# A change to a kernel

A Trainium2 kernel in Tile for eight cores. Each change is traced through the code before it is run; then its result is given, and at the end why.

## The inputs

From the reference program:

~~~python
kernel_name = 'mk_adaln_d1_jaxref_r8_9622e4'
~~~

The reference program's inputs, by name, type and shape, before any split over the cores:

~~~text
L0_attn_input: bfloat16 [8, 512, 128]
L0_attn_qkv: bfloat16 [128, 3, 16, 64]
L0_attn_q_bias: bfloat16 [16, 64]
L0_attn_positional: bfloat16 [32, 16, 64]
L0_attn_out_kernel: bfloat16 [1024, 128]
L0_attn_out_bias: bfloat16 [128]
L0_ffn_Wg: bfloat16 [128, 16]
L0_ffn_bg: bfloat16 [16]
L0_ffn_W1: bfloat16 [16, 128, 512]
L0_ffn_b1: bfloat16 [16, 512]
L0_ffn_W2: bfloat16 [16, 512, 128]
L0_ffn_b2: bfloat16 [16, 128]
L0_c: bfloat16 [8, 128]
L0_wmod: bfloat16 [128, 768]
~~~

## The kernel

This version passes the check below.

~~~python
import contextlib
import numpy as np
import ml_dtypes
import concourse.bass as bass
import concourse.tile as tile
from concourse import mybir
from concourse.kernels.custom_comms.operand import DstId, remote_transfer
from concourse.libnrt import PhysicalAddress, get_dma_mask_from_physical, logical_to_physical_core_id
BF = mybir.dt.bfloat16
F16 = mybir.dt.float16
F32 = mybir.dt.float32
I32 = mybir.dt.int32
ALU = mybir.AluOpType
AF = mybir.ActivationFunctionType
AX = mybir.AxisListType
S, D, NH, HS, NF = 512, 128, 16, 64, 32
NE, HID, CAP = 16, 512, 256
NT = 4
SLOT = 32
NOV = 15
NSLOT = 1024
QS = float((3.0 * D * HS * NH) ** -0.25)
OS = float((NH * HS * D) ** -0.25)
KAPPA = float(np.sqrt(2.0) * NF ** -0.5 * HS ** -0.5)
MAGIC = 12582912.0
OFF = [0, 512, 896, 1152]
UNITS = [[0], [1], [2, 3]]
def input_shard_spec():
    b = ("core_a", "core_b", "hbm")
    return {"L0_attn_input": (b, None, None), "L0_c": (b, None)}
def _tables():
    pos = np.arange(S, dtype=np.float64)[:, None]
    idx = np.arange(NF)[None, :]
    ang = pos * 1250 ** (-(idx // 2 * 2) / NF)
    sn, cs = np.sin(ang).T, np.cos(ang).T
    even = (np.arange(NF) % 2 == 0)[:, None]
    key = np.where(even, sn, cs)
    t1 = np.where(even, -cs, cs) * (KAPPA * QS)
    t2 = sn * (KAPPA * QS)
    one = np.ones((64, S))
    ta = np.concatenate([one, t1, t2])
    tb = np.concatenate([t1, t2, one])
    swap = np.zeros((128, 32))
    swap[np.arange(32), np.arange(32) ^ 1] = 1
    small = np.concatenate([np.eye(128), swap, np.triu(np.ones((128, 128)), 1)], axis=1)
    bf = ml_dtypes.bfloat16
    return small.astype(bf), np.concatenate([ta, tb], axis=1).astype(bf), np.concatenate([key, key]).astype(bf)
def kernel(tc, ins, outs):
    nc = tc.nc
    V, A, G, T, SY = nc.vector, nc.scalar, nc.gpsimd, nc.tensor, nc.sync
    out = outs[0]
    pid = G.partition_id()
    tabs = _tables()
    smalld = nc.inline_tensor(tabs[0], name="tsmall")
    rotd = nc.inline_tensor(tabs[1], name="trot")
    keyd = nc.inline_tensor(tabs[2], name="tkey")
    with (
        tc.tile_pool(name="sb", bufs=1) as sb,
        tc.tile_pool(name="wk", bufs=2) as wk,
        contextlib.ExitStack() as stack,
    ):
        ps = stack.enter_context(tc.tile_pool(name="ps", bufs=1, space=bass.MemoryType.PSUM))
        def pS():
            return ps.tile([128, 2, 512], F32, name="pS", tag="S", bufs=2)
        def pSb():
            return ps.tile([128, 512], BF, name="pSb", tag="S", bufs=2)
        def pO(shape=(128, 512), dt=F32):
            return ps.tile(list(shape), dt, name="pO", tag="O", bufs=1)
        def pT(dt=F32, n=512):
            return ps.tile([128, n], dt, name="pT", tag="T", bufs=3)
        def tl(shape, dt, name):
            return sb.tile(shape, dt, name=name)
        warm = tl([128, 512], BF, "warm")
        V.memset(warm[:], 1.0)
        ones = warm[:, 0:128]
        scr = tl([128, 1], F32, "scr")
        A.activation(scr[:], warm[:, 0:1], AF.Exp)
        x = tl([128, NT, D], BF, "x")
        SY.dma_start(out=x[:], in_=ins["L0_attn_input"][0].rearrange("(t p) d -> p t d", p=128))
        cT = tl([128, 1], BF, "cT")
        A.dma_start(out=cT[:], in_=ins["L0_c"][:, :].rearrange("o d -> d o"))
        tab = tl([128, 288], BF, "tab")
        SY.dma_start(out=tab[:], in_=smalld[:, :])
        wmod = tl([128, 768], BF, "wmod")
        A.dma_start(out=wmod[:], in_=ins["L0_wmod"][:, :])
        qkv = tl([128, 3, 1024], BF, "qkv")
        def ldqkv(i):
            SY.dma_start(out=qkv[:, i, :], in_=ins["L0_attn_qkv"][:, i].rearrange("d n h -> d (n h)"))
        ldqkv(0)
        posn = tl([32, 1024], BF, "posn")
        A.dma_start(out=posn[:], in_=ins["L0_attn_positional"][:, :, :].rearrange("f n h -> f (n h)"))
        qbr = tl([8, 128], BF, "qbr")
        A.dma_start(out=qbr[:], in_=ins["L0_attn_q_bias"][:, :].rearrange("(g a) h -> g (a h)", a=2))
        ldqkv(1)
        rot = tl([128, 2, 512], BF, "rot")
        SY.dma_start(out=rot[:].rearrange("p a b -> p (a b)"), in_=rotd[:, :])
        NK = 3
        KA = [tl([128, 512], BF, f"KA{s}") for s in range(NK)]
        KB = [tl([128, 512], BF, f"KB{s}") for s in range(NK)]
        for s in range(NK):
            SY.dma_start(out=KA[s][64:128, :], in_=keyd[:, :])
            SY.dma_start(out=KB[s][0:64, :], in_=keyd[:, :])
            if s == 0:
                ldqkv(2)
        xr = tl([128, NT, D], BF, "xr")
        ob = tl([128, D], BF, "ob")
        wo = tl([128, 8, D], BF, "wo")
        wg = tl([128, NE], BF, "wg")
        bg = tl([1, NE], BF, "bg")
        b1 = tl([128, HID], BF, "b1")
        G.memset(b1[:], 0.0)
        b2 = tl([NE, D], BF, "b2")
        w1 = tl([128, NE, 512], BF, "w1")
        w2 = tl([128, NE, 4, D], BF, "w2")
        def ldlate(g):
            if g == 0:
                SY.dma_start(out=ob[:], in_=ins["L0_attn_out_bias"][:].unsqueeze(0).to_broadcast([128, D]))
                SY.dma_start(out=wo[:], in_=ins["L0_attn_out_kernel"][:, :].rearrange("(g p) d -> p g d", p=128))
            elif g == 1:
                SY.dma_start(out=xr[:], in_=ins["L0_attn_input"][0].rearrange("(p t) d -> p t d", t=NT))
                SY.dma_start(out=wg[:], in_=ins["L0_ffn_Wg"][:, :])
                SY.dma_start(out=bg[:], in_=ins["L0_ffn_bg"][:].unsqueeze(0))
            elif g == 2:
                for k in range(4):
                    SY.dma_start(out=b1[32 * k:32 * k + NE, :], in_=ins["L0_ffn_b1"][:, :])
                SY.dma_start(out=b2[:], in_=ins["L0_ffn_b2"][:, :])
        def ldw(i):
            e0 = (i % 4) * 4
            if i < 4:
                SY.dma_start(out=w1[:, e0:e0 + 4, :], in_=ins["L0_ffn_W1"][e0:e0 + 4].rearrange("e d h -> d e h"))
            else:
                SY.dma_start(out=w2[:, e0:e0 + 4].rearrange("p e a b -> p e (a b)"), in_=ins["L0_ffn_W2"][e0:e0 + 4].rearrange("e (p c) d -> p e (c d)", c=4))
        ident = tab[:, 0:128]
        swap = tab[:, 128:160]
        triS = tab[:, 160:288]
        V1 = tl([128, NT, NH, 65], BF, "V1")
        G.memset(V1[:, :, :, 64:65], 1.0)
        onesf = tl([128, 16], F32, "onesf")
        G.memset(onesf[:], 1.0)
        half = tl([128, NT], F32, "half")
        G.memset(half[:], -0.5)
        fb = tl([1, 1], F32, "fb")
        G.memset(fb[:], 255.5)
        ioi = tl([128, NSLOT], I32, "ioi")
        G.iota(ioi[:], pattern=[[1, NSLOT]], base=0, channel_multiplier=0)
        pidi = tl([128, 8], I32, "pidi")
        G.iota(pidi[:], pattern=[[128, 8]], base=0, channel_multiplier=1)
        def moments(src, nm, mid=None, rs=None, fill=None):
            st = wk.tile([128, NT, 6], F32, name="st" + nm, tag="lnst")
            mv = wk.tile([128, NT, 2], F32, name="mv" + nm, tag="lnmv")
            if rs is None:
                rs = tl([128, NT], F32, "rs" + nm)
            ve = wk.tile([128, NT], F32, name="ve" + nm, tag="lnve")
            def stat(t):
                V.bn_stats(st[:, t, :], src(t))
            def aggr(t):
                V.bn_aggr(mv[:, t, :], st[:, t, :])
            def power(h):
                c = slice(2 * h, 2 * h + 2)
                V.tensor_scalar(ve[:, c], mv[:, c, 1], 1e-5, None, op0=ALU.add)
                G.tensor_tensor(rs[:, c], ve[:, c], half[:, c], op=ALU.pow)
            stat(0)
            stat(1)
            if mid is not None:
                mid()
            stat(2)
            aggr(0)
            aggr(1)
            stat(3)
            power(0)
            if fill is not None:
                fill()
            aggr(2)
            aggr(3)
            power(1)
            return mv, rs
        ET = mybir.EngineType
        man = tc.manual_schedule(engines={ET.PE, ET.Activation, ET.DVE, ET.Pool, ET.SP})
        man.__enter__()
        pw0 = pS()
        for _ in range(7):
            T.matmul(pw0[:, 0, :], lhsT=ones, rhs=warm[:], start=True, stop=True)
        th = tl([128, 1], F32, "th")
        A.activation(th[:], cT[:], AF.Tanh, scale=0.5)
        xh = tl([128, NT, D], BF, "xh")
        pidmi = tl([128, 1], I32, "pidmi")
        sl = tl([128, 1], F32, "sl")
        sil = tl([128, 1], BF, "sil")
        def silu():
            V.tensor_scalar(sl[:], th[:], 1.0, 0.5, op0=ALU.add, op1=ALU.mult)
            V.tensor_tensor(sil[:], sl[:], cT[:], op=ALU.mult)
        mva, rsa = moments(lambda t: x[:, t, :], "a", fill=silu)
        pm = pT()
        for k in range(6):
            T.matmul(pm[:, k:k + 1], lhsT=wmod[:, k * 128:(k + 1) * 128], rhs=sil[:], start=True, stop=True)
        modc = tl([128, 6], F32, "modc")
        ca1 = tl([128, 2], F32, "ca1")
        def xhat(t):
            V.tensor_scalar(xh[:, t, :], x[:, t, :], mva[:, t, 0:1], rsa[:, t:t + 1], op0=ALU.subtract, op1=ALU.mult)
        V.tensor_scalar(pidmi[:], pidi[:, 0:1], 31, None, op0=ALU.bitwise_and)
        xhat(0)
        xhat(1)
        V.tensor_copy(modc[:], pm[:, 0:6])
        xhat(2)
        xhat(3)
        V.tensor_scalar(ca1[:, 0:1], modc[:, 1:2], 1.0, None, op0=ALU.add)
        V.tensor_scalar(ca1[:, 1:2], modc[:, 4:5], 1.0, None, op0=ALU.add)
        WQ = [tl([128, 8, 128], BF, f"WQ{ab}") for ab in range(2)]
        wqv = qkv[:, 0, :].rearrange("p (g a c) -> p g a c", a=2, c=64)
        G.tensor_copy(WQ[0][:, :, 0:64], wqv[:, :, 0, :])
        G.tensor_copy(WQ[1][:, :, 64:128], wqv[:, :, 1, :])
        iof = tl([128, NSLOT], F16, "iof")
        io16 = tl([128, 16], F32, "io16")
        rev16 = tl([128, 16], F32, "rev16")
        e32 = tl([128, 16], F32, "e32")
        e32m = tl([128, 16], F32, "e32m")
        pidf = tl([128, 8], F32, "pidf")
        E = tl([128, NSLOT], BF, "E")
        lmask = tl([128, 16], F32, "lmask")
        identh = tl([128, 128], F16, "identh")
        ctx = tl([128, 16], F32, "ctx")
        sbc = tl([128, 1], BF, "sbc")
        cvec = tl([128, 16], F32, "cvec")
        pidm = tl([128, 1], F32, "pidm")
        rmask = tl([128, 8], F32, "rmask")
        G.tensor_copy(iof[:, 0:512], ioi[:, 0:512])
        G.tensor_copy(iof[:, 512:1024], ioi[:, 512:1024])
        G.tensor_copy(io16[:], ioi[:, 0:16])
        G.tensor_scalar(rev16[:], io16[:], -1.0, 16.0, op0=ALU.mult, op1=ALU.add)
        G.tensor_scalar(e32[:], io16[:], 32.0, -1.0, op0=ALU.mult, op1=ALU.add)
        G.tensor_scalar(e32m[:], io16[:], 32.0, -480.0, op0=ALU.mult, op1=ALU.add)
        G.tensor_copy(pidf[:], pidi[:])
        G.tensor_copy(pidm[:], pidmi[:])
        G.tensor_scalar(E[:, 0:512].rearrange("p (a b) -> p a b", b=SLOT), io16[:].unsqueeze(2).to_broadcast([128, 16, SLOT]), pidm[:, 0:1], None, op0=ALU.is_equal)
        G.memset(lmask[:, 0:8], 1.0)
        G.memset(lmask[:, 8:16], 0.0)
        G.tensor_copy(rmask[:], lmask[:, bass.ds(8 - pid, 8)])
        G.memset(ctx[:, 0:1], 0.0)
        ptq = pO((128, 1024), BF)
        wqT = tl([128, 8, 128], BF, "wqT")
        for g in range(8):
            T.transpose(ptq[:, g * 128:(g + 1) * 128], qkv[:, 0, g * 128:(g + 1) * 128], ident)
        A.copy(wqT[:, 0:4, :].rearrange("p a b -> p (a b)"), ptq[:, 0:512])
        ptp = pT(BF, 512)
        for g in range(8):
            T.transpose(ptp[:, g * 64:g * 64 + 32], posn[:, g * 128:(g + 1) * 128], ident[0:32, 0:32])
            T.transpose(ptp[:, g * 64 + 32:g * 64 + 64], posn[:, g * 128:(g + 1) * 128], swap[0:32, :])
        posT = tl([128, 8, 64], BF, "posT")
        A.copy(posT[:].rearrange("p a b -> p (a b)"), ptp[:])
        ptr = pT(BF, 512)
        for t in range(NT):
            T.transpose(ptr[:, t * 128:(t + 1) * 128], xh[:, t, :], ident)
        V.tensor_copy(wqT[:, 4:8, :].rearrange("p a b -> p (a b)"), ptq[:, 512:1024])
        hT = tl([128, S], BF, "hT")
        V.tensor_scalar(hT[:], ptr[:], ca1[:, 0:1], modc[:, 0:1], op0=ALU.mult, op1=ALU.add)
        pw = [pS(), pS()]
        for ab in range(2):
            r = slice(ab * 64, ab * 64 + 64)
            for g in range(8):
                T.matmul(pw[ab][:, 0, g * 64:(g + 1) * 64], lhsT=wqT[r, g, :], rhs=posT[r, g, :], start=True, stop=True)
        pqb = pT(BF, 512)
        T.transpose(pqb[:, 0:8], qbr[:], ident[0:8, 0:8])
        qbc = tl([128, 8], BF, "qbc")
        V.tensor_copy(qbc[:], pqb[:, 0:8])
        A.copy(WQ[0][:, :, 64:128], pw[0][:, 0, :].rearrange("p (g c) -> p g c", g=8))
        V.tensor_copy(WQ[1][:, :, 0:64], pw[1][:, 0, :].rearrange("p (g c) -> p g c", g=8))
        bc = tl([128, 2, 8], F32, "bc")
        def qbias():
            V.tensor_scalar(bc[0:64, 0, :], qbc[0:64, :], 1.0 / QS, None, op0=ALU.mult)
            V.tensor_scalar(bc[64:128, 1, :], qbc[64:128, :], 1.0 / QS, None, op0=ALU.mult)
            pcb = pO()
            for g in range(8):
                T.matmul(pcb[64:128, g:g + 1], lhsT=posT[0:64, g, :], rhs=qbc[0:64, g:g + 1], start=True, stop=True)
                T.matmul(pcb[0:64, 8 + g:9 + g], lhsT=posT[64:128, g, :], rhs=qbc[64:128, g:g + 1], start=True, stop=True)
            V.tensor_scalar(bc[64:128, 0, :], pcb[64:128, 0:8], 1.0 / QS, None, op0=ALU.mult)
            V.tensor_scalar(bc[0:64, 1, :], pcb[0:64, 8:16], 1.0 / QS, None, op0=ALU.mult)
        KSC = QS * QS / 8.0
        def proj_v(t, hf, eng):
            pv_ = pT()
            T.matmul(pv_[:], lhsT=hT[:, t * 128:(t + 1) * 128], rhs=qkv[:, 2, hf * 512:(hf + 1) * 512], start=True, stop=True)
            eng(V1[:, t, hf * 8:(hf + 1) * 8, 0:64], pv_[:].rearrange("p (n h) -> p n h", h=64))
        def proj_q1(g, ab):
            pq = pT()
            T.matmul(pq[:], lhsT=WQ[ab][:, g, :], rhs=hT[:], start=True, stop=True)
            q = wk.tile([128, S], BF, name=f"Q{ab}", tag=f"Q{ab}", bufs=2)
            V.scalar_tensor_tensor(q[:], pq[:], bc[:, ab, g:g + 1], rot[:, ab, :], op0=ALU.add, op1=ALU.mult)
            return q
        def proj_k(g, direct):
            s = g % NK
            pk = pT()
            T.matmul(pk[:], lhsT=qkv[:, 1, g * 128:(g + 1) * 128], rhs=hT[:], start=True, stop=True)
            if direct:
                A.mul(KA[s][0:64, :], pk[0:64, :], KSC)
                A.mul(KB[s][64:128, :], pk[64:128, :], KSC)
            else:
                k2 = wk.tile([128, S], BF, name="k2", tag="k2", bufs=2)
                A.mul(k2[:], pk[:], KSC)
                SY.dma_start(out=KA[s][0:64, :], in_=k2[0:64, :])
                SY.dma_start(out=KB[s][64:128, :], in_=k2[64:128, :])
        oT = tl([128, 8, S], BF, "oT")
        rinv = tl([128, 8, NT, 2], F32, "rinv")
        def newPT():
            return wk.tile([128, 2, 1280], BF, name="PT", tag="PT", bufs=2)
        def score_unit(g, Q, PT, u, negm=None):
            K = (KA[g % NK], KB[g % NK])
            sp = pS()
            n = 0
            for j in u:
                w = S - 128 * j
                for ab in range(2):
                    T.matmul(sp[:, ab, n:n + w], lhsT=K[ab][:, j * 128:(j + 1) * 128], rhs=Q[ab][:, j * 128:S], start=True, stop=negm is None)
                    if negm is not None:
                        T.matmul(sp[:, ab, n:n + w], lhsT=ident[0:2, ab:ab + 1].to_broadcast([2, 128]), rhs=negm[:, j * 128:S], start=False, stop=True)
                n += w
            o0 = OFF[u[0]]
            A.activation(PT[:, :, o0:o0 + n], sp[:, :, 0:n], AF.Exp)
            for j in u:
                blk = PT[:, :, OFF[j]:OFF[j] + 128]
                G.affine_select(blk, blk, pattern=[[0, 2], [1, 128]], compare_op=ALU.is_ge, fill=0.0, base=0, channel_multiplier=-1)
        def newON():
            return wk.tile([128, NT, 128], BF, name="oN", tag="oN", bufs=2)
        def pv_half(g, PT, oN, b, tag="O"):
            o = ps.tile([128, 2, 2, 65], F32, name="pv", tag=tag, bufs=2 if tag == "S" else 1)
            for ii in range(2):
                i = 2 * b + ii
                for ab in range(2):
                    for j in range(i + 1):
                        c0 = OFF[j] + (i - j) * 128
                        T.matmul(o[:, ii, ab, :], lhsT=PT[:, ab, c0:c0 + 128], rhs=V1[:, j, 2 * g + ab, :], start=(j == 0), stop=(j == i))
            norm_half(rinv[:, g, 2 * b:2 * b + 2, :], o, oN, b)
        def norm_half(ri, o, oN, b):
            V.reciprocal(ri, o[:, :, :, 64])
            dst = oN[:, 2 * b:2 * b + 2, :].rearrange("p i (a h) -> p i a h", a=2)
            V.tensor_tensor(dst, o[:, :, :, 0:64], ri.unsqueeze(3).to_broadcast([128, 2, 2, 64]), op=ALU.mult)
        def transp(g, oN, engs):
            pt = pT(BF, 512)
            n = len(engs)
            for h in range(n):
                i0, i1 = h * NT // n, (h + 1) * NT // n
                for i in range(i0, i1):
                    T.transpose(pt[:, i * 128:(i + 1) * 128], oN[:, i, :], ident)
                dst = oT[:, g, i0 * 128:i1 * 128]
                engs[h](dst, pt[:, i0 * 128:i1 * 128])
        def gates_a():
            pg = pT()
            for i, k in enumerate((2, 5)):
                T.matmul(pg[:, i * 128:(i + 1) * 128], lhsT=sil[:].to_broadcast([128, 128]), rhs=wmod[:, k * 128:(k + 1) * 128], start=True, stop=True)
            A.copy(graw[:], pg[:, 0:256])
        graw = tl([128, 256], F32, "graw")
        gsg = tl([128, 256], F32, "gsg")
        gmag = tl([128, 256], F32, "gmag")
        gab = tl([128, 2, 128], F32, "gab")
        wos = tl([128, 8, D], BF, "wos")
        gas = tl([128, D], F32, "gas")
        gob = tl([128, D], F32, "gob")
        gobh = tl([128, D], BF, "gobh")
        gb2 = tl([33, D], BF, "gb2")
        G.memset(gb2[:], 0.0)
        gsteps = [
            lambda: G.tensor_scalar(gsg[:], graw[:], 0.0, 2.0, op0=ALU.is_ge, op1=ALU.mult),
            lambda: G.tensor_scalar(gsg[:], gsg[:], -1.0, None, op0=ALU.add),
            lambda: G.tensor_tensor(gmag[:], graw[:], gsg[:], op=ALU.mult),
            lambda: G.tensor_scalar(gmag[:], gmag[:], 0.25, None, op0=ALU.max),
            lambda: G.tensor_tensor(gab[:].rearrange("p a b -> p (a b)"), gmag[:], gsg[:], op=ALU.mult),
            lambda: G.tensor_scalar(gas[:], gab[:, 0, :], QS * OS, None, op0=ALU.mult),
            lambda: G.tensor_tensor(wos[:, 0:4], wo[:, 0:4], gas[:].unsqueeze(1).to_broadcast([128, 4, D]), op=ALU.mult),
            lambda: G.tensor_tensor(wos[:, 4:8], wo[:, 4:8], gas[:].unsqueeze(1).to_broadcast([128, 4, D]), op=ALU.mult),
            lambda: G.tensor_tensor(gob[:], gab[:, 0, :], ob[:], op=ALU.mult),
            lambda: G.tensor_copy(gobh[:], gob[:]),
            lambda: (G.tensor_copy(gb2[0:1, :], gob[0:1, :]), G.tensor_tensor(gb2[32:33, :], gob[32:33, :], gobh[32:33, :], op=ALU.subtract)),
            lambda: G.tensor_copy(sbc[:], modc[:, 3:4]),
            lambda: G.tensor_copy(identh[:], ident),
            lambda: G.tensor_scalar(wgs[:], wg[:], ca1[:, 1:2], None, op0=ALU.mult),
            lambda: G.tensor_copy(wgsb[:], wgs[:]),
        ]
        wgs = tl([128, NE], F32, "wgs")
        wgsb = tl([128, NE], BF, "wgsb")
        wgc = tl([128, NE], BF, "wgc")
        def router_consts():
            pcv = pT()
            T.matmul(pcv[:, 0:16], lhsT=sbc[:].to_broadcast([128, 128]), rhs=wg[:], start=True, stop=False, skip_group_check=True)
            T.matmul(pcv[:, 0:16], lhsT=ones[0:1, :], rhs=bg[:], start=False, stop=True, skip_group_check=True)
            T.matmul(pcv[:, 16:32], lhsT=ones, rhs=wgsb[:], start=False, stop=True, skip_group_check=True)
            V.tensor_copy(cvec[:], pcv[:, 0:16])
            V.scalar_tensor_tensor(wgc[:], pcv[:, 16:32], -1.0 / D, wgs[:], op0=ALU.mult, op1=ALU.add)
        def gstep(n):
            for _ in range(n):
                if gsteps:
                    gsteps.pop(0)()
        proj_k(0, True)
        qbias()
        Qn = [proj_q1(0, 0), proj_q1(0, 1)]
        proj_k(1, False)
        PTs, oNs = {}, {}
        for g in range(7):
            Q = Qn
            Qn = [None, None]
            PTs[g] = newPT()
            score_unit(g, Q, PTs[g], UNITS[0])
            gstep(g > 1)
            if g >= 1:
                oNs[g - 1] = newON()
                pv_half(g - 1, PTs[g - 1], oNs[g - 1], 0)
            if g < 7:
                Qn[0] = proj_q1(g + 1, 0)
            if g >= 2:
                transp(g - 2, oNs[g - 2], [V.tensor_copy])
            elif g == 0:
                proj_v(0, 0, V.tensor_copy)
            score_unit(g, Q, PTs[g], UNITS[1])
            gstep(g > 1)
            if g < 7:
                Qn[1] = proj_q1(g + 1, 1)
            score_unit(g, Q, PTs[g], UNITS[2])
            if g >= 1:
                pv_half(g - 1, PTs[g - 1], oNs[g - 1], 1)
            if g == 0:
                proj_v(1, 0, A.copy)
            if g < 6:
                proj_k(g + 2, False)
            if g == 0:
                proj_v(2, 0, V.tensor_copy)
                proj_v(3, 0, A.copy)
            if 1 <= g < 5:
                proj_v(g - 1, 1, A.copy if g % 2 == 0 else V.tensor_copy)
            if g == 1:
                gates_a()
            if g == 6:
                router_consts()
            gstep(g > 0)
            if g:
                ldw(g - 1)
            ldlate(g)
        def residual(hs=(0, 1)):
            for h in hs:
                T.matmul(py[h][:, 0:256], lhsT=ident, rhs=xr[:, 2 * h:2 * h + 2, :].rearrange("p a b -> p (a b)"), start=True, stop=False, skip_group_check=True)
                T.matmul(py[h][:, 0:256].rearrange("p (a b) -> p a b", b=D), lhsT=ones[0:33, :], rhs=gb2[:].unsqueeze(1).to_broadcast([33, 2, D]), start=False, stop=False, skip_group_check=True)
        def pyt(t):
            return py[t // 2][:, (t % 2) * 128:(t % 2 + 1) * 128]
        def outproj(lhs, w, last=False):
            for t in range(NT):
                T.matmul(pyt(t), lhsT=lhs.rearrange("p (q t) -> p t q", t=NT)[:, t, :], rhs=w, start=False, stop=last, skip_group_check=True)
        def oproj(g):
            outproj(oT[:, g, :], wos[:, g, :], g == 7)
        x1 = tl([128, NT, D], F32, "x1")
        xh2 = tl([128, NT, D], BF, "xh2")
        PTs[7] = newPT()
        score_unit(7, Qn, PTs[7], UNITS[0])
        gstep(30)
        oNs[6] = newON()
        pv_half(6, PTs[6], oNs[6], 0)
        score_unit(7, Qn, PTs[7], UNITS[1])
        transp(5, oNs[5], [V.tensor_copy])
        py = [pT(), pT()]
        residual((0,))
        score_unit(7, Qn, PTs[7], UNITS[2])
        residual((1,))
        allx = [tl([128, 8, 2, D], BF, f"allx{k}") for k in range(2)]
        for k in range(2):
            A.mul(allx[k][:].rearrange("p (a r) t d -> p a (r t d)", a=4), warm[:].unsqueeze(1).to_broadcast([128, 4, 512]), 0.0)
        pv_half(6, PTs[6], oNs[6], 1)
        ldw(6)
        ldw(7)
        oNs[7] = newON()
        pv_half(7, PTs[7], oNs[7], 0, "S")
        oproj(0)
        transp(6, oNs[6], [V.tensor_copy])
        oproj(1)
        pv_half(7, PTs[7], oNs[7], 1, "S")
        def transp7(h):
            pt = pSb()
            for i in range(2 * h, 2 * h + 2):
                T.transpose(pt[:, i * 128:(i + 1) * 128], oNs[7][:, i, :], ident)
            V.tensor_copy(oT[:, 7, h * 256:(h + 1) * 256], pt[:, h * 256:(h + 1) * 256])
        for g in range(2, 6):
            oproj(g)
        transp7(0)
        transp7(1)
        oproj(6)
        rv = rinv[:].rearrange("p a b c -> p (a b c)")
        ok1 = tl([128, 64], F32, "ok1")
        G.tensor_scalar(ok1[:], rv, 1e-30, None, op0=ALU.is_ge)
        ok2 = tl([128, 64], F32, "ok2")
        G.tensor_scalar(ok2[:], rv, 1e25, None, op0=ALU.is_le)
        ok = tl([128, 64], BF, "ok")
        G.tensor_tensor(ok[:], ok1[:], ok2[:], op=ALU.mult)
        pf = pO()
        T.matmul(pf[0:1, 0:64], lhsT=ones[:, 0:1], rhs=ok[:], start=True, stop=True)
        bad64 = tl([1, 64], F32, "bad64")
        bad = tl([1, 1], I32, "bad")
        badf = tl([1, 1], F32, "badf")
        A.activation(bad64[:], pf[0:1, 0:64], AF.Relu, scale=-2.0, bias=fb[:], accum_out=badf[:])
        A.copy(bad[:], badf[:])
        oproj(7)
        xb = tl([128, NT, D], BF, "xb")
        nmr = tl([128, NT], F32, "nmr")
        ngm = tl([128, NT], F32, "ngm")
        rs2 = tl([128, NT], F32, "rs2")
        h2T = tl([128, S], BF, "h2T")
        lgs = tl([128, NT * 16], F32, "lgs")
        def ln2():
            def cpx(h):
                A.copy(xb[:, 2 * h:2 * h + 2, :].rearrange("p a b -> p (a b)"), py[h][:, 0:256])
            cpx(1)
            mv, rs = moments(pyt, "b", lambda: cpx(0), rs2)
            ptr2 = pSb()
            for t in (2, 3, 0, 1):
                T.transpose(ptr2[:, t * 128:(t + 1) * 128], xb[:, t, :], ident)
            A.copy(h2T[:], ptr2[:])
            pl = pO()
            for t in range(NT):
                T.matmul(pl[:, t * 16:(t + 1) * 16], lhsT=h2T[:, t * 128:(t + 1) * 128], rhs=wgc[:], start=True, stop=True)
            A.copy(lgs[:], pl[:, 0:64])
            V.tensor_scalar(ngm[:], mv[:, :, 0], -1.0, None, op0=ALU.mult)
        ln2()
        man.__exit__(None, None, None)
        flag = nc.values_load(bad[0:1, 0:1], min_val=0, max_val=20000)
        with tc.If(flag > 0):
            negmask = tl([128, 128], BF, "negmask")
            G.memset(negmask[:], 0.0)
            G.affine_select(negmask[:], negmask[:], pattern=[[-1, 128]], compare_op=ALU.is_ge, fill=-1e30, base=0, channel_multiplier=1)
            residual()
            bcs = tl([128, 2], F32, "bcs")
            oTs = tl([128, S], BF, "oTs")
            mx8 = tl([128, NT, 2], BF, "mx8")
            negm = tl([2, S], BF, "negm")
            with tc.For_i(0, 8, 1) as g:
                K = (KA[0], KB[0])
                pk = pT()
                T.matmul(pk[:], lhsT=qkv[:, 1, bass.ds(g * 128, 128)], rhs=hT[:], start=True, stop=True)
                A.mul(KA[0][0:64, :], pk[0:64, :], KSC)
                V.tensor_scalar(KB[0][64:128, :], pk[64:128, :], KSC, None, op0=ALU.mult)
                V.tensor_copy(bcs[:], bc[:, :, bass.ds(g, 1)].rearrange("p a b -> p (a b)"))
                Q = []
                for ab in range(2):
                    pq = pT()
                    T.matmul(pq[:], lhsT=WQ[ab][:, bass.ds(g, 1), :].rearrange("p a b -> p (a b)"), rhs=hT[:], start=True, stop=True)
                    q = wk.tile([128, S], BF, name=f"Q{ab}", tag=f"Q{ab}", bufs=2)
                    V.scalar_tensor_tensor(q[:], pq[:], bcs[:, ab:ab + 1], rot[:, ab, :], op0=ALU.add, op1=ALU.mult)
                    Q.append(q)
                for i in range(NT):
                    sp = pS()
                    n = (i + 1) * 128
                    for ab in range(2):
                        T.matmul(sp[:, ab, 0:n], lhsT=Q[ab][:, i * 128:n], rhs=K[ab][:, 0:n], start=True, stop=False)
                        T.matmul(sp[:, ab, i * 128:n], lhsT=ident, rhs=negmask[:], start=False, stop=True)
                    V.tensor_reduce(mx8[:, i, :], sp[:, :, 0:n], axis=AX.X, op=ALU.max)
                pn = pO((128, 512), BF)
                for i in range(NT):
                    T.transpose(pn[0:2, i * 128:(i + 1) * 128], mx8[:, i, :], ident)
                V.tensor_scalar(negm[:], pn[0:2, :], -1.0, None, op0=ALU.mult)
                PT = newPT()
                for u in UNITS:
                    score_unit(0, Q, PT, u, negm)
                oN = newON()
                for b in range(2):
                    o = pO((128, 2, 2, 65))
                    for ii in range(2):
                        i = 2 * b + ii
                        for ab in range(2):
                            for j in range(i + 1):
                                c0 = OFF[j] + (i - j) * 128
                                T.matmul(o[:, ii, ab, :], lhsT=PT[:, ab, c0:c0 + 128], rhs=V1[:, j, bass.ds(g * 2 + ab, 1), :].rearrange("p a b -> p (a b)"), start=(j == 0), stop=(j == i))
                    norm_half(rinv[:, 0, 2 * b:2 * b + 2, :], o, oN, b)
                pt = pT(BF, 512)
                for i in range(NT):
                    T.transpose(pt[:, i * 128:(i + 1) * 128], oN[:, i, :], ident)
                V.tensor_copy(oTs[:], pt[:])
                outproj(oTs[:], wos[:, bass.ds(g, 1), :].rearrange("p a b -> p (a b)"))
            ln2()
        man = tc.manual_schedule(engines={ET.PE, ET.Activation, ET.DVE, ET.Pool, ET.SP})
        man.__enter__()
        pwr = pS()
        for _ in range(5):
            T.matmul(pwr[:, 0, :], lhsT=ones, rhs=warm[:], start=True, stop=True)
        L = tl([128, NT, 16], F32, "L")
        G.tensor_tensor(nmr[:], ngm[:], rs2[:], op=ALU.mult)
        V.tensor_tensor(L[:], lgs[:].rearrange("p (a b) -> p a b", b=16), rs2[:].unsqueeze(2).to_broadcast([128, NT, 16]), op=ALU.mult)
        V.tensor_tensor(L[:], L[:], cvec[:].unsqueeze(1).to_broadcast([128, NT, 16]), op=ALU.add)
        for t in range(NT):
            A.activation(xh2[:, t, :], pyt(t), AF.Identity, bias=nmr[:, t:t + 1], scale=rs2[:, t:t + 1])
        mx = tl([128, NT], F32, "mx")
        V.tensor_reduce(mx[:], L[:], axis=AX.X, op=ALU.max)
        tie = tl([128, NT, 16], F32, "tie")
        Dl = tl([128, NT, 16], F32, "Dl")
        V.tensor_tensor(Dl[:], L[:], mx[:].unsqueeze(2).to_broadcast([128, NT, 16]), op=ALU.subtract)
        V.scalar_tensor_tensor(tie[:], Dl[:], 0.0, rev16[:].unsqueeze(1).to_broadcast([128, NT, 16]), op0=ALU.is_ge, op1=ALU.mult)
        mt = tl([128, NT], F32, "mt")
        V.tensor_reduce(mt[:], tie[:], axis=AX.X, op=ALU.max)
        oh = tl([128, NT, 16], BF, "oh")
        V.tensor_tensor(oh[:], tie[:], mt[:].unsqueeze(2).to_broadcast([128, NT, 16]), op=ALU.is_equal)
        Ex = tl([128, NT, 16], F32, "Ex")
        A.activation(Ex[:], Dl[:], AF.Exp)
        gs = tl([128, NT], F32, "gs")
        V.tensor_reduce(gs[:], Ex[:], axis=AX.X, op=ALU.add)
        gt = tl([128, NT], F32, "gt")
        V.reciprocal(gt[:], gs[:])
        for h in range(2):
            A.copy(x1[:, 2 * h:2 * h + 2, :].rearrange("p a b -> p (a b)"), py[h][:, 0:256])
        pr = pO()
        pn_ = pS()[:, 0, :]
        for j in range(NT):
            T.matmul(pn_[:, 0:16], lhsT=ones, rhs=oh[:, j, :], start=(j == 0), stop=(j == NT - 1))
        for j in range(NT):
            T.matmul(pr[:, 0:64].rearrange("p (a b) -> p a b", b=16), lhsT=triS, rhs=oh[:, j, :].unsqueeze(1).to_broadcast([128, NT, 16]), start=(j == 0), stop=False, skip_group_check=True)
        for j in range(NT):
            T.matmul(pr[:, j * 16:64].rearrange("p (a b) -> p a b", b=16), lhsT=ident, rhs=oh[:, j, :].unsqueeze(1).to_broadcast([128, NT - j, 16]), start=False, stop=(j == NT - 1), skip_group_check=True)
        pwr = pS()
        for _ in range(4):
            T.matmul(pwr[:, 0, :], lhsT=ones, rhs=warm[:], start=True, stop=True)
        n1 = tl([128, 16], I32, "n1")
        V.tensor_scalar(n1[:], pn_[:, 0:16], 1.0, -1.0, op0=ALU.max, op1=ALU.add)
        te = tl([128, 16], I32, "te")
        V.tensor_scalar(te[:], n1[:], 5, None, op0=ALU.arith_shift_right)
        V.tensor_tensor_scan(ctx[:, 1:16], onesf[:, 0:15], te[:, 0:15], 0.0, op0=ALU.mult, op1=ALU.add)
        cnt = tl([128, 16], F32, "cnt")
        A.copy(cnt[:], pn_[:, 0:16])
        rk = tl([128, NT, 16], F32, "rk")
        prv = pr[:, 0:64].rearrange("p (a b) -> p a b", b=16)
        A.copy(rk[:], prv)
        d2 = tl([128, NT, 16], F32, "d2")
        V.tensor_tensor(d2[:], prv, e32[:].unsqueeze(1).to_broadcast([128, NT, 16]), op=ALU.add)
        ba = tl([128, 16], F32, "ba")
        V.scalar_tensor_tensor(ba[:], ctx[:], float(SLOT), e32m[:], op0=ALU.mult, op1=ALU.subtract)
        cmp = tl([128, 16, 15], F32, "cmp")
        V.tensor_tensor(cmp[:], ctx[:, 1:16].unsqueeze(1).to_broadcast([128, 16, 15]), io16[:].unsqueeze(2).to_broadcast([128, 16, 15]), op=ALU.is_le)
        d1 = tl([128, NT, 16], F32, "d1")
        V.scalar_tensor_tensor(d1[:], prv, 32.5, ba[:].unsqueeze(1).to_broadcast([128, NT, 16]), op0=ALU.is_gt, op1=ALU.mult)
        tef = tl([128, 16], I32, "tef")
        with nc.allow_low_precision(reason="integer counts"):
            V.tensor_reduce(tef[:], cmp[:], axis=AX.X, op=ALU.add)
        V.tensor_tensor(d1[:], d1[:], d2[:], op=ALU.add)
        V.tensor_tensor(d1[:], d1[:], oh[:], op=ALU.mult)
        dest = tl([128, NT], F32, "dest")
        V.tensor_reduce(dest[:], d1[:], axis=AX.X, op=ALU.add)
        wov1 = tl([128, NOV, 512], BF, "wov1")
        wov2 = tl([128, NOV, 4, D], BF, "wov2")
        def dyn(eng, u0, u1):
            regs = [eng.alloc_register(f"te{i}") for i in range(u0, u1)]
            eng.load(regs, tef[0:1, u0:u1])
            return [eng.snap(r, min_val=0, max_val=NE - 1) for r in regs]
        def cp1(fn, v, u):
            fn(wov1[:, u, :], w1[:, bass.ds(v, 1), :].rearrange("p a b -> p (a b)"))
        def cp2(fn, v, u):
            fn(wov2[:, u].rearrange("p a b -> p (a b)"), w2[:, bass.ds(v, 1)].rearrange("p e a b -> p (e a b)"))
        every = tl([128, 8, 16], F32, "every")
        sps = list(range(0, 8))
        evs = dyn(SY, 0, 15)
        for u in sps:
            SY.dma_start(out=wov1[:, u, :], in_=ins["L0_ffn_W1"][bass.ds(evs[u], 1)].rearrange("e d h -> d (e h)"))
        for u in range(8):
            SY.dma_start(out=wov2[:, u].rearrange("p a b -> p (a b)"), in_=ins["L0_ffn_W2"][bass.ds(evs[u], 1)].rearrange("e (p c) d -> p (e c d)", c=4))
        eva = dyn(A, 8, 12)
        cp1(A.copy, eva[0], 8)
        desth = tl([128, NT], F16, "desth")
        G.tensor_copy(desth[:], dest[:])
        sel = tl([128, 2, NT, 512], BF, "sel")
        for hf in range(2):
            for t in range(NT):
                V.tensor_scalar(sel[:, hf, t, :], iof[:, hf * 512:(hf + 1) * 512], dest[:, t:t + 1], None, op0=ALU.is_equal)
            if hf == 1:
                V.tensor_scalar(E[:, 512:1024].rearrange("p (a b) -> p a b", b=SLOT), tef[:].unsqueeze(2).to_broadcast([128, 16, SLOT]), pidm[:, 0:1], None, op0=ALU.is_equal)
        evg = dyn(G, 11, 15)
        tcc = tc.collective(replica_groups=[list(range(8))], shared_outs=[every[:]], sems=1)
        cc = tcc.__enter__()
        cc.remote_dma_broadcast_einops(every[:], cnt[:], remote_sem=cc.sems[0], repeat="R p f -> S p R f")
        for u in range(11, 15):
            cp1(G.tensor_copy, evg[u - 11], u)
        xs = tl([128, NSLOT], BF, "xs")
        hh = tl([128, 4, NSLOT], BF, "hh")
        y = tl([128, 8, D], BF, "y")
        gbb = gab[:, 1, :].unsqueeze(1).to_broadcast([128, 4, D])
        def ebc(hf, n0, n1):
            return E[0:16, hf * 512 + n0 * SLOT:hf * 512 + n1 * SLOT]
        def hcs(ap, hc):
            return ap.rearrange("p (q c) -> p c q", c=4)[:, hc, :]
        def b1mm(dst, hf):
            for hc in range(4):
                r = slice(32 * hc, 32 * hc + 32)
                T.matmul(dst[hc], lhsT=hcs(b1[r, :], hc), rhs=E[r, hf * 512:(hf + 1) * 512], start=True, stop=False, skip_group_check=True)
        def relu(k, dst, src):
            if k:
                A.activation(dst, src, AF.Relu)
            else:
                V.tensor_scalar(dst, src, 0.0, None, op0=ALU.max)
        def sort(hf):
            px = pB(4 + hf)
            for t in range(NT):
                T.matmul(px[:], lhsT=xh2[:, t, :], rhs=sel[:, hf, t, :], start=(t == 0), stop=(t == NT - 1))
            A.activation(xs[:, hf * 512:(hf + 1) * 512], px[:], AF.Identity, bias=modc[:, 3:4], scale=ca1[:, 1:2])
        def ffn2(hf, ks):
            n = 4 // len(ks)
            p = [pB(k) for k in ks]
            for s in range(4):
                s_ = s % n
                T.matmul(p[s // n][:, s_ * 128:(s_ + 1) * 128], lhsT=ebc(hf, 4 * s, 4 * s + 4), rhs=b2[:], start=(s_ == 0), stop=False, skip_group_check=True)
            for hc in range(4):
                for s in range(4):
                    s_ = s % n
                    for c in range(4):
                        u = 4 * s + c
                        if hf and u >= NOV:
                            continue
                        w = (wov2 if hf else w2)[:, u, hc, :]
                        c0 = hf * 512 + u * SLOT
                        T.matmul(p[s // n][c * 32:(c + 1) * 32, s_ * 128:(s_ + 1) * 128], lhsT=hh[:, hc, c0:c0 + SLOT], rhs=w, start=False, stop=(hc == 3), skip_group_check=True, tile_position=(0, c * 32))
            for k in range(len(ks)):
                V.tensor_tensor(y[:, hf * 4 + k * n:hf * 4 + k * n + n, :], p[k][:, 0:n * 128].rearrange("p (a b) -> p a b", b=128), gbb[:, 0:n], op=ALU.mult)
        P2 = tl([128, 8, S], BF, "P2")
        db = tl([128, S], F16, "db")
        def p2(s):
            V.tensor_scalar(P2[:, s, :], db[:], pidf[:, s:s + 1], None, op0=ALU.is_equal)
        stack.close()
        pt8 = stack.enter_context(tc.tile_pool(name="pt8", bufs=1, space=bass.MemoryType.PSUM))
        def pB(k):
            return pt8.tile([128, 512], F32, name=f"pB{k}", tag=f"b{k}", bufs=1)
        bank = [pB(k)[:] for k in range(4)]
        b1mm(bank, 0)
        pdb = pB(6)
        for t in range(NT):
            T.matmul(pdb[:, t * 128:(t + 1) * 128], lhsT=desth[:, t:t + 1].to_broadcast([128, 128]), rhs=identh[:], start=True, stop=True)
        A.copy(db[:], pdb[:])
        sort(0)
        sort(1)
        cp1(A.copy, eva[1], 9)
        cp1(A.copy, eva[2], 10)
        for s in range(4):
            p2(s)
        for hc in range(4):
            for u in range(16):
                T.matmul(bank[hc][:, u * SLOT:(u + 1) * SLOT], lhsT=hcs(w1[:, u, :], hc), rhs=xs[:, u * SLOT:(u + 1) * SLOT], start=False, stop=True, skip_group_check=True)
            relu(hc % 2, hh[:, hc, 0:512], bank[hc])
        bankd = [pB(k)[:] for k in range(4, 8)]
        b1mm(bankd, 1)
        evv = dyn(V, 8, 15)
        for u in range(8, 12):
            cp2(V.tensor_copy, evv[u - 8], u)
        for u in range(12, 15):
            cp2(G.tensor_copy, evg[u - 11], u)
        cc.wait_inc(cc.sems[0], 16, acquire=[every[:]])
        tcc.__exit__(None, None, None)
        ffn2(0, [1])
        for hc in range(4):
            for u in range(NOV):
                T.matmul(bankd[hc][:, u * SLOT:(u + 1) * SLOT], lhsT=hcs(wov1[:, u, :], hc), rhs=xs[:, 512 + u * SLOT:512 + (u + 1) * SLOT], start=False, stop=True, skip_group_check=True)
            relu(hc % 2, hh[:, hc, 512:512 + NOV * SLOT], bankd[hc][:, 0:NOV * SLOT])
        pz = [pB(2), pB(3)]
        def unsort(hf, i):
            for s in range(4 * hf, 4 * hf + 4):
                T.matmul(pz[i // 2][:, (i % 2) * 128:(i % 2 + 1) * 128], lhsT=P2[:, s, i * 128:(i + 1) * 128], rhs=y[:, s, :], start=(i % 2 == 0 and s == 0), stop=(s == 7), skip_group_check=True)
        em = tl([128, 8, 16], F32, "em")
        base = tl([128, 16], F32, "base")
        gp = tl([128, NT, 16], F32, "gp")
        gpos = tl([128, NT], F32, "gpos")
        gk = tl([128, NT], F32, "gk")
        V.tensor_tensor(em[:], every[:], rmask[:].unsqueeze(2).to_broadcast([128, 8, 16]), op=ALU.mult)
        p2(4)
        V.tensor_reduce(base[:], em[:].rearrange("p r e -> p e r"), axis=AX.X, op=ALU.add)
        p2(5)
        V.tensor_tensor(gp[:], rk[:], base[:].unsqueeze(1).to_broadcast([128, NT, 16]), op=ALU.add)
        p2(6)
        V.tensor_tensor(gp[:], gp[:], oh[:], op=ALU.mult)
        p2(7)
        V.tensor_reduce(gpos[:], gp[:], axis=AX.X, op=ALU.add)
        V.scalar_tensor_tensor(gk[:], gpos[:], float(CAP), gt[:], op0=ALU.is_le, op1=ALU.mult)
        unsort(0, 0)
        unsort(0, 1)
        ffn2(1, [0, 1])
        unsort(0, 2)
        unsort(0, 3)
        fin = [tl([128, 2, D], BF, f"fin{k}") for k in range(2)]
        for k in range(2):
            unsort(1, 2 * k)
            unsort(1, 2 * k + 1)
            for i in range(2 * k, 2 * k + 2):
                V.scalar_tensor_tensor(fin[k][:, i % 2, :], pz[k][:, (i % 2) * 128:(i % 2 + 1) * 128], gk[:, i:i + 1], x1[:, i, :], op0=ALU.mult, op1=ALU.add)
        man.__exit__(None, None, None)
        with tc.collective(replica_groups=[list(range(8))], shared_outs=[allx[0][:], allx[1][:]], sems=2) as cc:
            for arm in tc.SwitchCoreId([ET.Pool], n=512):
                me, lg = int(arm) % 128, arm.logical
                rank = lg % 8
                phys = [logical_to_physical_core_id(lg - rank + r, arm.node_id_4, trn_type="TRN2") for r in range(8)]
                root = PhysicalAddress.from_phys(phys[0], node_id=arm.node_id_4)
                for k in range(2):
                    cc.remote_dma_fused([
                        remote_transfer(
                            dst_ids=[DstId(rid=root.rid, pnc=root.pnc)],
                            dma_engine_mask=get_dma_mask_from_physical(me, phys[0]),
                            remote_sem=cc.sems[k].sem,
                            src=fin[k][:].rearrange("p t d -> p (t d)"),
                            dst=allx[k][:, rank].rearrange("p t d -> p (t d)"),
                        )
                    ])
                if rank == 0:
                    total = sum(bin(get_dma_mask_from_physical(p, phys[0])).count("1") for p in phys)
                    for k in range(2):
                        cc.wait_inc(cc.sems[k], total, acquire=[allx[k][:]])
            for k in range(2):
                SY.dma_start(out=out[:, :, :].rearrange("b (p k t) d -> k p b t d", k=2, t=2)[k], in_=allx[k][:])
~~~

## The check

Each version is built for the chip and then run in the instruction-level simulator with its race detector on. The run must end, and the outputs must be finite and agree with the reference within bounds. A version can fail by a data race, a semaphore race, a deadlock, NaN or inf, wrong values, a read of memory that it has not written, or a refusal by the build. The simulator fills memory that was never written with NaN and refuses most reads of bytes that still belong to an earlier tile. Tile gives a tile its slot at its first write; tiles of one tag take their slots in the order in which the code first writes them, while other ready work may be reordered; a deadlock over slots is found when the kernel is built. The race detector takes semaphore waits and drains, with what follows from them, as order. Queue order serves between TensorE's matmuls and transposes, except in the row-tile case below; on another engine it does not order a compute instruction's write after an earlier compute instruction's read, whatever the distance. It also counts as data races, when nothing orders them, two engines on one PSUM bank and 32-partition quadrant, reads included; two matmuls from different row tiles of one tiling mode into one bank and quadrant; and two Pool instructions in which different Q7 cores both read or both write the same 16 partitions, the cores being counted from each operand's start partition. A wait on an engine's compute instruction covers its earlier compute instructions. Most reads of SBUF or PSUM bytes last written under another tensor's name are refused, padding included.

## Change 1, to the kernel above

~~~diff
--- before.py
+++ after.py
@@ -223,19 +223,6 @@
         cvec = tl([128, 16], F32, "cvec")
         pidm = tl([128, 1], F32, "pidm")
         rmask = tl([128, 8], F32, "rmask")
-        G.tensor_copy(iof[:, 0:512], ioi[:, 0:512])
-        G.tensor_copy(iof[:, 512:1024], ioi[:, 512:1024])
-        G.tensor_copy(io16[:], ioi[:, 0:16])
-        G.tensor_scalar(rev16[:], io16[:], -1.0, 16.0, op0=ALU.mult, op1=ALU.add)
-        G.tensor_scalar(e32[:], io16[:], 32.0, -1.0, op0=ALU.mult, op1=ALU.add)
-        G.tensor_scalar(e32m[:], io16[:], 32.0, -480.0, op0=ALU.mult, op1=ALU.add)
-        G.tensor_copy(pidf[:], pidi[:])
-        G.tensor_copy(pidm[:], pidmi[:])
-        G.tensor_scalar(E[:, 0:512].rearrange("p (a b) -> p a b", b=SLOT), io16[:].unsqueeze(2).to_broadcast([128, 16, SLOT]), pidm[:, 0:1], None, op0=ALU.is_equal)
-        G.memset(lmask[:, 0:8], 1.0)
-        G.memset(lmask[:, 8:16], 0.0)
-        G.tensor_copy(rmask[:], lmask[:, bass.ds(8 - pid, 8)])
-        G.memset(ctx[:, 0:1], 0.0)
         ptq = pO((128, 1024), BF)
         wqT = tl([128, 8, 128], BF, "wqT")
         for g in range(8):
@@ -253,21 +240,31 @@
         V.tensor_copy(wqT[:, 4:8, :].rearrange("p a b -> p (a b)"), ptq[:, 512:1024])
         hT = tl([128, S], BF, "hT")
         V.tensor_scalar(hT[:], ptr[:], ca1[:, 0:1], modc[:, 0:1], op0=ALU.mult, op1=ALU.add)
+        def rotw(dst, g0, g1, ab, c0=0):
+            r = slice(ab * 64, ab * 64 + 64)
+            for g in range(g0, g1):
+                T.matmul(dst[:, c0 + (g - g0) * 64:c0 + (g - g0 + 1) * 64], lhsT=wqT[r, g, :], rhs=posT[r, g, :], start=(g == g0 and c0 == 0), stop=True, skip_group_check=True)
+        def wq_dst(ab, g0, g1):
+            return WQ[ab][:, g0:g1, 64 - 64 * ab:128 - 64 * ab]
         pw = [pS(), pS()]
         for ab in range(2):
-            r = slice(ab * 64, ab * 64 + 64)
-            for g in range(8):
-                T.matmul(pw[ab][:, 0, g * 64:(g + 1) * 64], lhsT=wqT[r, g, :], rhs=posT[r, g, :], start=True, stop=True)
+            rotw(pw[ab][:, 0, :], 0, 4, ab)
         pqb = pT(BF, 512)
         T.transpose(pqb[:, 0:8], qbr[:], ident[0:8, 0:8])
         qbc = tl([128, 8], BF, "qbc")
         V.tensor_copy(qbc[:], pqb[:, 0:8])
-        A.copy(WQ[0][:, :, 64:128], pw[0][:, 0, :].rearrange("p (g c) -> p g c", g=8))
-        V.tensor_copy(WQ[1][:, :, 0:64], pw[1][:, 0, :].rearrange("p (g c) -> p g c", g=8))
+        A.copy(wq_dst(0, 0, 4), pw[0][:, 0, 0:256].rearrange("p (g c) -> p g c", g=4))
+        V.tensor_copy(wq_dst(1, 0, 4), pw[1][:, 0, 0:256].rearrange("p (g c) -> p g c", g=4))
+        def rest_wq():
+            p = pT()
+            rotw(p, 4, 8, 0)
+            rotw(p, 4, 8, 1, 256)
+            A.copy(wq_dst(0, 4, 8), p[:, 0:256].rearrange("p (g c) -> p g c", g=4))
+            A.copy(wq_dst(1, 4, 8), p[:, 256:512].rearrange("p (g c) -> p g c", g=4))
         bc = tl([128, 2, 8], F32, "bc")
         def qbias():
-            V.tensor_scalar(bc[0:64, 0, :], qbc[0:64, :], 1.0 / QS, None, op0=ALU.mult)
-            V.tensor_scalar(bc[64:128, 1, :], qbc[64:128, :], 1.0 / QS, None, op0=ALU.mult)
+            G.tensor_scalar(bc[0:64, 0, :], qbc[0:64, :], 1.0 / QS, None, op0=ALU.mult)
+            G.tensor_scalar(bc[64:128, 1, :], qbc[64:128, :], 1.0 / QS, None, op0=ALU.mult)
             pcb = pO()
             for g in range(8):
                 T.matmul(pcb[64:128, g:g + 1], lhsT=posT[0:64, g, :], rhs=qbc[0:64, g:g + 1], start=True, stop=True)
@@ -389,6 +386,19 @@
                     gsteps.pop(0)()
         proj_k(0, True)
         qbias()
+        G.tensor_copy(iof[:, 0:512], ioi[:, 0:512])
+        G.tensor_copy(iof[:, 512:1024], ioi[:, 512:1024])
+        G.tensor_copy(io16[:], ioi[:, 0:16])
+        G.tensor_scalar(rev16[:], io16[:], -1.0, 16.0, op0=ALU.mult, op1=ALU.add)
+        G.tensor_scalar(e32[:], io16[:], 32.0, -1.0, op0=ALU.mult, op1=ALU.add)
+        G.tensor_scalar(e32m[:], io16[:], 32.0, -480.0, op0=ALU.mult, op1=ALU.add)
+        G.tensor_copy(pidf[:], pidi[:])
+        G.tensor_copy(pidm[:], pidmi[:])
+        G.tensor_scalar(E[:, 0:512].rearrange("p (a b) -> p a b", b=SLOT), io16[:].unsqueeze(2).to_broadcast([128, 16, SLOT]), pidm[:, 0:1], None, op0=ALU.is_equal)
+        G.memset(lmask[:, 0:8], 1.0)
+        G.memset(lmask[:, 8:16], 0.0)
+        G.tensor_copy(rmask[:], lmask[:, bass.ds(8 - pid, 8)])
+        G.memset(ctx[:, 0:1], 0.0)
         Qn = [proj_q1(0, 0), proj_q1(0, 1)]
         proj_k(1, False)
         PTs, oNs = {}, {}
@@ -424,6 +434,7 @@
             if 1 <= g < 5:
                 proj_v(g - 1, 1, A.copy if g % 2 == 0 else V.tensor_copy)
             if g == 1:
+                rest_wq()
                 gates_a()
             if g == 6:
                 router_consts()
~~~

### Trace

1. Hunks in the diff's order.
- Hunk 1 removes thirteen Pool instructions (iof, io16, rev16, e32, e32m, pidf, pidm, E[:, 0:512], lmask, rmask, ctx[:, 0:1]) from before the first transposes.
- Hunk 2a adds `rotw` and `wq_dst`. The early loop now rotates groups 0..3 only, into `pw[ab][:, 0, 0:256]` (tag S), and the copies into `WQ` cover groups 0..3.
- Hunk 2b adds `rest_wq`: one `pT()` tile `p` (tag T, one 2 KiB bank), eight matmuls for groups 4..7, two ScalarE copies to `WQ[0]` and `WQ[1]`.
- Hunk 2c moves two `bc` writes in `qbias` from VectorE to Pool.
- Hunk 3 places the thirteen Pool instructions after `qbias()`.
- Hunk 4 calls `rest_wq()` at g == 1, before `gates_a()`.

2. Moved Pool block: does anything read those bytes before the new place? `iof`, `rev16`, `e32`, `e32m`, `cmp`'s `io16`, `ctx`, `rmask` and `E` are read after the If block; `pidf` is read in `p2`, later still. Within the block the order is unchanged: `io16` before `rev16`, `pidm` before `E`, `lmask` before `rmask`. `pidmi` is written by `V.tensor_scalar(pidmi[:], ...)`, earlier. Closed by those reads.

3. Two `bc` writes on Pool. Operands are `qbc`, a BF SBUF tile, and `bc`, an F32 SBUF tile, so no PSUM operand reaches Pool. Partitions 0..63 and 64..127 are disjoint in the two instructions. The other halves are written by VectorE from `pcb`, at `bc[64:128, 0, :]` and `bc[0:64, 1, :]`, so no byte is written twice. The Q7 question: `bc[64:128, 1, :]` starts at 64, so core 0 is counted on 64..79; the other Pool write is on 0..63, so these two share no 16 partitions. `proj_q1` reads `bc[:, ab, g:g + 1]` on VectorE after a Pool write, a cross-engine dependency that Tile turns into a wait. Likely closed.

4. Could that wait form a cycle? Pool waits for `V.tensor_copy(qbc[:], pqb[:, 0:8])`, which waits for a transpose. Pool's earlier work (`WQ[0][:, :, 0:64]`, `WQ[1][:, :, 64:128]`, the `gb2` memset) needs only DMA data. VectorE's first need of the Pool result is in `proj_q1(0, 0)`, after `qbc` in VectorE order. No cycle.

5. Early rotation. For ab = 0 the operands are rows 0..63, for ab = 1 rows 64..127. The outputs go to `pw[0][:, 0, ...]` and `pw[1][:, 0, ...]`, two tiles of [128, 2, 512] F32, each of two banks; so the two row tiles write different banks. Columns are 0:64, 64:128, 128:192, 192:256.
The start flag is `start=(g == g0 and c0 == 0)`: true at g = 0, false at 1, 2, 3. By the Trainium skill's PSUM page the first clears the bits of the whole bank over the quadrants written, and a matmul without the flag overwrites where the bit is clear. Columns 64:256 are clear, so each is overwritten. Values are right.

6. Shapes of the copies. `wq_dst(0, 0, 4)` is `WQ[0][:, 0:4, 64:128]`, and `wq_dst(1, 0, 4)` is `WQ[1][:, 0:4, 0:64]`: both [128, 4, 64], as is the source viewed with g = 4. Columns match the removed copies' columns.

7. Is `WQ` for groups 4..7 ready when read? `proj_q1(g + 1, ab)` at g = 0, 1, 2 reads groups 1, 2, 3. Group 4 is read at g = 3; `rest_wq` runs at the end of g = 1. The fallback loop with `bass.ds(g, 1)` comes after the main loop. All eight groups are written first. Closed by `if g == 1: rest_wq()`.

8. Slots of tag T. At g = 1 the tile of `rest_wq` is first written after `proj_v(0, 1, ...)`'s tile and before that of `gates_a`; each is drained by its own copies, and three slots serve. In ScalarE order the two copies of `p` come before `A.copy(graw[:], ...)`. No wait runs backwards.

9. The eight matmuls of `rest_wq`. `p = pT()` is [128, 512] F32, exactly one bank. `rotw(p, 4, 8, 0)` has r = 0:64 and writes columns 0:64 (g = 4, start true), 64:128, 128:192, 192:256 (g = 7). `rotw(p, 4, 8, 1, 256)` has r = 64:128 and writes 256:320 (g = 4, start false) up to 448:512. Bits: the one start clears the whole bank, later columns are clear, so flags give the right values if the order held.

10. Does order hold between the two halves? Each lhsT is `wqT[r, g, :]`, K = 64 and M = 128, so each output covers partitions 0..127, all four quadrants. The row tile follows from where lhsT starts in SBUF: partition 0 for ab = 0, 64 for ab = 1. So these are two row tiles of one tiling mode (64 rows, 128 columns), and both write one bank in every quadrant. The last of the first half (g = 7, columns 192:256, row tile 0) is followed directly on the TensorE queue by the first of the second half (g = 4, columns 256:320, row tile 64).
Queue order serves except across row tiles. Disjoint columns do not help: the Trainium skill's PSUM page says that two TensorE writes from different row tiles of one mode into one bank and quadrant collide, and that software has to synchronise them.

11. Could a wait between the halves supply the order? The second half reads `wqT` and `posT`, both written by ScalarE and VectorE copies long before, with waits already met at step 5. Nothing between the two `rotw` calls is on another engine; the two `A.copy` reads of `p` come after both. The code holds no `wait` or drain there. Tile's own bank tracking gives two TensorE instructions queue order only, which does not cover row tiles. So nothing orders them.

12. Other row-tile cases, for comparison. In `qbias`, `pcb[64:128, g:g + 1]` takes rows 0:64 and `pcb[0:64, 8 + g:9 + g]` takes rows 64:128, but the partitions differ, so quadrants 2, 3 against 0, 1: no conflict. `b1mm` gives each 32-row tile its own bank `dst[hc]`. The original rotation put the two row tiles in separate `pS` tiles. Within one tile, only `rest_wq` shares a bank and quadrants between two row tiles of one tiling mode.

13. Weighing. The moved Pool block, the Pool `bc` writes and the flags all close. The fault is the sharing of `p` between row tiles 0 and 64 in `rest_wq`: no semaphore separates the two, and the conflict is there on every schedule since their queue positions are fixed by the manual schedule. Forecast: the race detector reports a PSUM bank conflict between those matmuls at g = 1.

Verdict before the run: it fails with a data race (chance of passing: 4 in 100).

### Result

The version failed with a data race.

~~~text
concourse.bass_interp.WorkerRaceCondition: Worker process crashed during simulation: 1 (exit code 1), 2 (exit code 1), 3 (exit code 1), 4 (exit code 1), 5 (exit code 1), 6 (exit code 1), 7 (exit code 1), 8 (exit code 1)
Worker 1 raised bass_rust.PsumBankConflict: PSUM bank conflict (core 0): PE WRITE(pT_462) and the earlier PE WRITE(pT_462) both use PSUM bank 6, partitions 0-31, and nothing orders them: the earlier instruction is PE instruction #242 and engine PE is only synchronized with PE instructions through #194. PSUM collision: two Tensor Engine matmuls from different row tiles (stationary operands at SBUF partitions 0 and 64, tiling mode 64x128) write the same PSUM bank quadrant (partitions 0-127 and 0-127) without ordering. The PE array runs different row tiles of one tiling mode concurrently; on trn2 [cut]
Prior Instruction I-466 :  PE Matmult out=[dt.float32@pT_462_set+192:[[512, 128], [1, 64]]] in=[dt.bfloat16@posT_258_set+448:[[512, 64], [1, 64]], dt.bfloat16@wqT_231_set+896:[[1024, 64], [1, 128]]] start_tensor_calc=False stop_tensor_calc=True tile_size=(64, 128) tile_position=(0, 0) ldweights=False  layer=timed_kernel
Current Instruction I-467 :  PE Matmult out=[dt.float32@pT_462_set+256:[[512, 128], [1, 64]]] in=[dt.bfloat16@posT_258_set+33024:[[512, 64], [1, 64]], dt.bfloat16@wqT_231_set+66048:[[1024, 64], [1, 128]]] start_tensor_calc=False stop_tensor_calc=True tile_size=(64, 128) tile_position=(64, 0) ldweights=False  layer=timed_kernel
Prior Instruction Traceback:
File "kernel.py", line 437, in kernel
rest_wq()
File "kernel.py", line 260, in rest_wq
rotw(p, 4, 8, 0)
File "kernel.py", line 246, in rotw
T.matmul(dst[:, c0 + (g - g0) * 64:c0 + (g - g0 + 1) * 64], lhsT=wqT[r, g, :], rhs=posT[r, g, :], start=(g == g0 and c0 == 0), stop=True, skip_group_check=
~~~

## Trying a fix

Steps 9 to 11 found this fault. Within pT_462, I-466 (g = 7, columns from 192, stationary start 0) and I-467 (g = 4, columns from 256, start 64) share bank 6; PE #242 is unordered, synchronized only through #194. Each `ab` needs its own bank, like the early pair `pw[0]`, `pw[1]`.

~~~diff
--- before.py
+++ after.py
@@ -257,9 +257,8 @@
         V.tensor_copy(wq_dst(1, 0, 4), pw[1][:, 0, 0:256].rearrange("p (g c) -> p g c", g=4))
         def rest_wq():
-            p = pT()
-            rotw(p, 4, 8, 0)
-            rotw(p, 4, 8, 1, 256)
-            A.copy(wq_dst(0, 4, 8), p[:, 0:256].rearrange("p (g c) -> p g c", g=4))
-            A.copy(wq_dst(1, 4, 8), p[:, 256:512].rearrange("p (g c) -> p g c", g=4))
+            for ab in range(2):
+                p = pT()
+                rotw(p, 4, 8, ab)
+                A.copy(wq_dst(ab, 4, 8), p[:, 0:256].rearrange("p (g c) -> p g c", g=4))
         bc = tl([128, 2, 8], F32, "bc")
         def qbias():
~~~

The two row tiles now write separate banks, and a reused slot waits for its last reader. Each tile opens with a start at g = 4 and fills columns 0:256. PSUM stays at eight banks: S four, O one, T three. The extra T tile is drained by its own ScalarE copy before `gates_a` copies, so no wait runs backwards. The moved Pool block and the Pool `bc` writes were largely exercised before the reported instruction. A later hidden fault is the remaining risk. Chance of passing: 93 in 100.

The patched version passed the check.

The run confirms that the patched version passes the whole check; it was not run on a chip. The patch cures the fault: each half has its own tile, and the second half waits at most for the last reader of the slot that its tile takes. It gives up one more tag T slot during `rest_wq`. "Each `ab` needs its own bank" is too strong: a wait on a semaphore between the halves would also order the writes. The start flag at each tile's g = 4 was not tested alone.

## Why change 1 failed

The Trainium skill's PSUM page gives the rule: different row tiles may not write one bank and quadrant at once, and software must order them. Before the change, `pw[0]` and `pw[1]` kept all eight groups of the two row tiles in different banks. A chip would show the fault too: the page measured error 1004 for such writes at four or more fp32 columns per matmul; these have 64.

The trace in hindsight. The trace's forecast was right, by the true cause; steps 9 to 11 decided it.

Step 11 is loose in "both written by ScalarE and VectorE copies": `posT` is written only by `A.copy`; only `wqT` has both writers. Its "waits already met at step 5" is false for `wqT` groups 4..7: step 5's early rotation reads groups 0..3 only, and `V.tensor_copy(wqT[:, 4:8, :]...)` writes the others. The finding survives, since both halves read those same groups and nothing stands between them.

Step 4 is false in saying that Pool's earlier work needs only DMA data: the `ALU.pow` instructions in `moments` read `ve`, which VectorE writes. Its conclusion stands, since those writes come before the copy to `qbc` in VectorE order. Step 2's "later still" is false against `rmask`, whose reader, the write of `em`, comes after `p2(0)` to `p2(3)`; all these reads still follow the moved block.

The patched version keeps the moved Pool block, the Pool `bc` writes and the late rotation of groups 4..7, and takes one tag T tile more; none of these stops it in the check.

To carry over. When matmuls from different row tiles of one tiling mode are packed into one PSUM tile, check whether their outputs share a bank and quadrant. If they do, disjoint columns and queue order do not separate them: a wait or an explicit drain has to order them, or they need different banks or quadrants.
